# A change to a kernel

A Trainium2 kernel in raw Bass for eight cores. Each change is traced through the code before it is run; then its result is given, and at the end why.

## The inputs

From the reference program:

~~~python
kernel_name = 'mk_macaron_d1_jaxref_1024_02a5f0'
def setup_inputs(seed: int = 0):
    np.random.seed(seed)
    _w = jnp.asarray
    def _L0_attn_setup():
        import jax, jax.numpy as jnp
        import numpy as np
        D_MODEL = 1024
        N_HEADS = 16
        HEAD_DIM = D_MODEL // N_HEADS
        key = jax.random.key(seed)
        ks = jax.random.split(key, 9)
        B, T = (2, 2048)
        s = 1.0 / np.sqrt(D_MODEL)
        x = jax.random.normal(ks[0], (B, T, D_MODEL), dtype=jnp.float32)
        Wq = jax.random.uniform(ks[1], (D_MODEL, D_MODEL), jnp.float32, -s, s)
        bq = jax.random.uniform(ks[2], (D_MODEL,), jnp.float32, -s, s)
        Wk = jax.random.uniform(ks[3], (D_MODEL, D_MODEL), jnp.float32, -s, s)
        bk = jax.random.uniform(ks[4], (D_MODEL,), jnp.float32, -s, s)
        Wv = jax.random.uniform(ks[5], (D_MODEL, D_MODEL), jnp.float32, -s, s)
        bv = jax.random.uniform(ks[6], (D_MODEL,), jnp.float32, -s, s)
        Wp = jax.random.uniform(ks[7], (D_MODEL, D_MODEL), jnp.float32, -s, s)
        bp = jax.random.uniform(ks[8], (D_MODEL,), jnp.float32, -s, s)
        return {'x': x, 'Wq': Wq, 'bq': bq, 'Wk': Wk, 'bk': bk, 'Wv': Wv, 'bv': bv, 'Wp': Wp, 'bp': bp}
    _L0_attn_in = _L0_attn_setup()
    def _L0_ffn_setup():
        import jax, jax.numpy as jnp
        import numpy as np
        E = 8
        K = 2
        D = 1024
        B, N = (4, 4096)
        DC = 512
        key = jax.random.key(seed)
        ks = jax.random.split(key, 6)
        x = jax.random.normal(ks[0], (B, N, D), jnp.float32)
        cond = jax.random.normal(ks[1], (B, N, DC), jnp.float32)
        mask = jnp.ones((B, N), jnp.float32)
        W_shared = jax.random.normal(ks[2], (D, D), jnp.float32) * 0.02
        W_expert = jax.random.normal(ks[3], (D, D), jnp.float32) * 0.02
        W_gate = jax.random.normal(ks[4], (D, E - 1), jnp.float32) * 0.02
        bias = jnp.zeros((D,), jnp.float32)
        return dict(x=x, cond=cond, mask=mask, W_shared=W_shared, W_expert=W_expert, W_gate=W_gate, bias=bias)
    _L0_ffn_in = _L0_ffn_setup()
    _d = {
        "L0_attn_x": _L0_attn_in["x"],
        "L0_attn_Wq": _L0_attn_in["Wq"],
        "L0_attn_bq": _L0_attn_in["bq"],
        "L0_attn_Wk": _L0_attn_in["Wk"],
        "L0_attn_bk": _L0_attn_in["bk"],
        "L0_attn_Wv": _L0_attn_in["Wv"],
        "L0_attn_bv": _L0_attn_in["bv"],
        "L0_attn_Wp": _L0_attn_in["Wp"],
        "L0_attn_bp": _L0_attn_in["bp"],
        "L0_ffn_cond": _L0_ffn_in["cond"],
        "L0_ffn_mask": _L0_ffn_in["mask"],
        "L0_ffn_W_shared": _L0_ffn_in["W_shared"],
        "L0_ffn_W_expert": _L0_ffn_in["W_expert"],
        "L0_ffn_W_gate": _L0_ffn_in["W_gate"],
        "L0_ffn_bias": _L0_ffn_in["bias"],
    }
    _x0 = _d["L0_attn_x"]
    _d["L0_attn_x"] = jax.random.normal(jax.random.fold_in(jax.random.key(seed), 1), (16, 2048, 1024), dtype=_x0.dtype)
    del _x0
    return _d
~~~

## The kernel

This version passes the check below. Parts that the changes do not touch are left out, as marked.

~~~python
import contextlib
import numpy as np
import concourse.bass as bass
import concourse.mybir as mybir
from concourse.bass_utils import run_bass_kernel_spmd
F32 = mybir.dt.float32
BF16 = mybir.dt.bfloat16
AF = mybir.ActivationFunctionType
ALU = mybir.AluOpType
AX = mybir.AxisListType
D = 1024
SEQ = 2048
NSEQ = 2
NCHUNK = 8
NTILE = 32
DCN = 8
HPN = 8
EPS = 1e-5
SCALE = 0.125
BOUND = -0.55 * SCALE
NXA = 6
NXC = 12
NXN = 4
NQK = 4
NVT = 3
NST = 6
QUADS = [(i // 4, i % 4, hp, j, i * HPN + hp) for i in range(NCHUNK) for hp in range(HPN)
         for j in range(0, 4 * (i % 4) + 4, 2)]
NQUAD = len(QUADS)
NUNIT = NCHUNK * HPN
START = [0] * (NUNIT + 1)
DIAG = [0] * (NQUAD + 1)
# ... lines 33 to 35 left out
LAG = 2
RING = 10240
LOC, PRED = [], []
for _u in range(NUNIT):
    _size = 512 + 1024 * (_u // HPN % 4 + 1)
    _best = None
    for _pos in [RING - _size, 0] + [e for _, e in LOC[-4:]]:
        if _pos + _size <= RING:
            _v = max([-1, _u - 4] + PRED[-1:] + [v for v in range(_u) if LOC[v][0] < _pos + _size and _pos < LOC[v][1]])
            if _best is None or _v < _best[0]:
                _best = (_v, _pos)
    LOC.append((_best[1], _best[1] + _size))
    PRED.append(_best[0])
def is_end(k):
    return 0 <= k < NQUAD and k + 1 == START[QUADS[k][4] + 1]
def is_diag(k):
    return 0 <= k < NQUAD and DIAG[k + 1] > DIAG[k]
def is_full(k):
    return 0 <= k < NQUAD and QUADS[k][3] < 4 * QUADS[k][1]
FULL = [0] * (NQUAD + 1)
for _k in range(NQUAD):
    FULL[_k + 1] = FULL[_k] + is_full(_k)
def is_first_diag(k):
    return is_diag(k) and not is_end(k)
QUSE = []
for _u in range(NUNIT):
    _c = _u // HPN % 4
    QUSE += [1 + sum(1 for _v in range(_u) if _v // HPN % 4)] * _c
def k_off(c, j):
    return max(0, j - 4 * c) * 128
WSLOT = [j % 14 for j in range(32)] + [4, 5, 6, 7, 8, 9, 0, 1] + [7, 8, 9, 8, 9, 9, 14, 15]
WUSE = [sum(WSLOT[i] == WSLOT[j] for i in range(j)) for j in range(48)]
WPREV = [max([-1] + [i for i in range(j) if WSLOT[i] == WSLOT[j]]) for j in range(48)]
ON_POOL = (17, 19, 21, 23)
def ffn_order(l, i):
    out = []
    for t in range(4):
        for h in range(2):
            out.append(("f", l, 4 * i + t, h))
        if t:
            out.append(("sx", l, 4 * i + t - 1))
    out.append(("sx", l, 4 * i + 3))
    return out
def qkv_order(i):
    return ([("q", i, hp) for hp in range(HPN)] + [("k", i, hp) for hp in range(HPN)]
            + [("v", 4 * i + t, h) for t in range(4) for h in range(2)])
def a_order():
    o = [("ld", n) for n in range(4)] + [("bl", 0)] + [("wl", j) for j in range(8)]
    o += [("ld", n) for n in range(4, 8)] + [("wl", j) for j in range(8, 14)]
    cast = list(range(16, 40))
    def one_cast():
        if cast:
            j = cast.pop(0)
            o.extend([("wc", j)] + [("wl", k) for k in range(40) if WPREV[k] == j])
    def ws(j):
        o.extend([("ws", j)] + [("wl", k) for k in range(40) if WPREV[k] == 2 * j or WPREV[k] == 2 * j + 1])
    o += [("br", 0), ("bb", 0, 0), ("bb", 0, 1), ("st", 0), ("rt", 0, 0), ("bc0", 0)]
    for n in range(4):
        if n < 3:
            o += [("st", n + 1), ("rt", 0, n + 1)]
        else:
            ws(0)
        o += [("a", 0, n), ("xf", 0, n), ("t", 0, n)]
    ws(1)
    o.append(("ga", 0, 0))
    o += [("pt", ("f", 0, n, 0), 4) for n in range(4)]
    ws(2)
    o += [("pt", ("f", 0, n, 0), 6) for n in range(4)]
    o.append(("gb", 0, 0))
    ws(3)
    o += [("br", 1), ("br", 2)]
    for n in range(4):
        o += [("st", n + 4), ("rt", 0, n + 4), ("a", 0, n + 4)]
        if n:
            o.append(("f", 0, n - 1, 0))
    ws(4)
    o.append(("xf", 0, 4))
    ws(5)
    o += [("xf", 0, 5), ("f", 0, 3, 0), ("t", 0, 4), ("t", 0, 5), ("xf", 0, 6), ("t", 0, 6), ("xf", 0, 7), ("t", 0, 7)]
    o += [("s1", n, 0) for n in range(4)] + [("ga", 0, 1)]
    o += [("bb", r, h) for r in (1, 2) for h in range(2)]
    o += [("gb", 0, 1)] + [("f", 0, n, 0) for n in range(4, 8)]
    o += [("pt", ("f", 0, n, 1), 4) for n in range(4)]
    ws(6)
    o += [("pt", ("f", 0, n, 1), 6) for n in range(4)]
    ws(7)
    for n in range(4):
        o += [("f", 0, n, 1), ("s1", n, 1), ("rt", 1, n)]
        one_cast()
        if n < 3:
            o.append(("a", 1, n))
            one_cast()
    o += [("f", 0, 4, 1), ("f", 0, 5, 1), ("t", 1, 0), ("t", 1, 1), ("a", 1, 3)]
    one_cast()
    o += [("f", 0, 6, 1), ("t", 1, 2), ("t", 1, 3), ("f", 0, 7, 1)]
    one_cast()
    for i in range(NCHUNK):
        aux = {k: [] for k in range(24)}
        if i == 0:
            for t in range(4):
                aux[t] += [("s1", 4 + t, 0), ("s1", 4 + t, 1)]
                aux[6 + t] += [("a", 1, 4 + t), ("t", 1, 4 + t)]
                aux[12 + t].append(("ld", 8 + t))
            aux[4].append(("r", 1, 1))
            for n in range(8):
                aux[2 + n].append(("sx", 0, n))
        elif i == 1:
            for t in range(4):
                aux[4 + t].append(("st", 8 + t))
                aux[9 + t] += [("a", 0, 8 + t), ("xf", 0, 8 + t), ("t", 0, 8 + t)]
            aux[8].append(("r", 0, 2))
            for t in range(2):
                aux[6 + t].append(("ld", 12 + t))
                aux[13 + t].append(("st", 12 + t))
            aux[14].append(("ga", 0, 2))
            aux[15].append(("gb", 0, 2))
        elif i < 7:
            aux[1].append(("r", 1, i + 1))
            for t in range(4):
                aux[2 + t] += [("a", 1, 4 * i + 4 + t), ("t", 1, 4 * i + 4 + t)]
        if 2 <= i < 6:
            for t in range(4):
                aux[4 + t].append(("ld", 4 * i + 8 + t))
                aux[8 + t].append(("st", 4 * i + 8 + t))
                aux[13 + t] += [("a", 0, 4 * i + 8 + t), ("xf", 0, 4 * i + 8 + t), ("t", 0, 4 * i + 8 + t)]
            aux[12].append(("r", 0, i + 2))
            aux[20].append(("ga", 0, i + 2))
            aux[22].append(("gb", 0, i + 2))
        if i == 2:
            aux[0] += [("wl", 40), ("wl", 41), ("wl", 42)]
            for t in range(3):
                aux[12 + 2 * t].append(("wc", 40 + t))
            aux[17] += [("wl", 43), ("wl", 44)]
        if i == 3:
            aux[8].append(("wc", 43))
            aux[10] += [("wc", 44), ("wl", 45)]
        if i == 4:
            aux[8].append(("wc", 45))
        if i == 6:
            aux[8] += [("wl", 46), ("wl", 47)]
            aux[18].append(("wc", 46))
            aux[20].append(("wc", 47))
# ... lines 178 to 261 left out
HEAVY = ("q", "k", "v", "f", "p")
DIRECT = NUNIT - 2
def loaded_by(i):
    return min(HPN * i + HPN, DIRECT) - 1
def step_cols(k):
    c, j = QUADS[k][1], QUADS[k][3]
    return [512 - k_off(c, j + m) for m in range(2)]
def valued(k):
    if k >= NQUAD:
        return [k - LAG]
    m = k - START[QUADS[k][4]]
    if m < 2:
        return [k - LAG] if k >= LAG else []
    return [] if m % 2 else [k - LAG, k - LAG + 1]
def scalar_work(k):
    w = sum(250 + 1.68 * n for n in step_cols(k)) if k < NQUAD else 0
    return w + 1230 * is_end(k - LAG)
def tensor_work(k):
    n = 0.42 * sum(step_cols(k)) if k < NQUAD else 0
    v = valued(k)
    d = [q for q in v if is_diag(q)]
    w = sum(216 * QUADS[q][1] for q in d if is_first_diag(q)) + sum(0.42 * sum(step_cols(q)) for q in d)
    return 240 + n + 120 * bool(v) + 0.42 * sum(sum(step_cols(q)) for q in v) + w
MATMUL = 213
NDC = 8
def make_order():
# ... lines 288 to 291 left out
    def loads():
        nonlocal loaded
        while loaded < NUNIT and START[loaded + 1] <= avail and START[PRED[loaded] + 1] <= max(0, k - LAG):
            out.append(("al", loaded))
            loaded += 1
    heavy = [e[0] in HEAVY for e in other]
    first = other.index(("v", 3, 1))
# ... lines 299 to 332 left out
    def store():
        u, left = stores.pop(0)
        if left > 2:
            out.append(("om", u))
        out.append(("os", u))
        stored.add(u)
    for n, e in enumerate(other):
# ... lines 340 to 345 left out
        if e[0] == "pt" or not heavy[n]:
            out.append(e)
            continue
        if n > first:
            p += 1
            hold -= 1
# ... lines 352 to 355 left out
            for m in range(NDC):
                free = NQUAD <= k < NQUAD + LAG or k < avail and (hold < 0 or k < before)
                if free and elapsed >= need and m not in (1, NDC - 1):
                    if m:
                        out.append(("pt", e, m))
                    step()
                elapsed += MATMUL
# ... lines 363 to 373 left out
        store()
    return out
ORDER = make_order()
def by_dma(e):
    return e[0] == "t" and (e[1], e[2] // 4) not in ((0, 0), (0, 1), (1, 0), (2, NCHUNK - 1))
SHARED = {}
EARLY = [0] * 8
_uses = [0] * 8
_banks = (5, 6, 7, 0, 1, 2, 3, 4)
_turn = 0
for _e in ORDER:
    if _e[0] == "pt":
        _e = _e[1]
    if _e == ("qd", 0):
        EARLY = list(_uses)
        _banks = (5, 6, 7)
    elif _e == ("oe", NUNIT - 1):
        _banks = (5, 6, 7, 0, 1, 2, 3, 4)
    if _e[0] == "qd":
        for _q in valued(_e[1]):
            if is_first_diag(_q):
                _e = ("bc", QUADS[_q][4])
    if _e[0] in ("bb", "t", "ga", "f", "q", "k", "v", "n", "b2", "bc", "p") and not by_dma(_e) and _e not in SHARED:
        _b = _banks[_turn % len(_banks)]
        _turn += 1
        SHARED[_e] = (_b, _uses[_b])
        _uses[_b] += 1
ATTENDED = {_e for _e in ORDER[ORDER.index(("oe", NUNIT - 1)):] if _e in SHARED}
ON_DVE = {("t", 0, 4), ("t", 0, 5)} | {("t", 1, _n) for _n in range(4)}
ON_ACT = {("a", 0, _n) for _n in range(4, 8)} | {("a", 1, _n) for _n in range(3)}
XNUSE = {}
for _e in ORDER:
    if _e[0] == "a":
        XNUSE[_e] = len(XNUSE)
XNENTRY = {v: k for k, v in XNUSE.items()}
TDMA = {}
for _e in ORDER:
    if by_dma(_e):
        _m = XNUSE[("a",) + _e[1:]] % NXN
        TDMA[_e] = (_m, 1 + sum(v[0] == _m for v in TDMA.values()))
RCOUNT = {}
_n = [0, 0, 0]
for _e in ORDER:
    if _e[0] in ("r", "rt"):
        _n[_e[1]] += 1
        for _t in range(4) if _e[0] == "r" else [_e[2]]:
            RCOUNT[_e[1], 4 * _e[2] + _t if _e[0] == "r" else _t] = _n[_e[1]]
def x_home(n):
    return (n, 0) if n < 8 else ((n - 8) % NXA, (n - 8) // NXA + 1)
def qk_n(i, hp, is_k):
    return 16 * i + 8 * is_k + hp
def build_program():
    nc = bass.Bass("TRN2", target_bir_lowering=False, dynamic_dma_scratch_size=4096)
    x_in = nc.dram_tensor("x", [NSEQ * SEQ, D], F32, kind="ExternalInput").ap()
    out = nc.dram_tensor("out", [NSEQ * SEQ, D], F32, kind="ExternalOutput").ap()
    wts = nc.dram_tensor("wts", [2, 4, 128, D], F32, kind="ExternalInput").ap()
    wte = nc.dram_tensor("wte", [2, 4, 128, D], F32, kind="ExternalInput").ap()
    wtq = nc.dram_tensor("wtq", [D, D], F32, kind="ExternalInput").ap()
    wtk = nc.dram_tensor("wtk", [D, D], F32, kind="ExternalInput").ap()
    wtv = nc.dram_tensor("wtv", [D, D], F32, kind="ExternalInput").ap()
    wtp = nc.dram_tensor("wtp", [D, D], F32, kind="ExternalInput").ap()
    wg = nc.dram_tensor("wg", [128, DCN, 7], F32, kind="ExternalInput").ap()
    b_q = nc.dram_tensor("b_q", [128, DCN], F32, kind="ExternalInput").ap()
    b_k = nc.dram_tensor("b_k", [128, DCN], F32, kind="ExternalInput").ap()
    b_v = nc.dram_tensor("b_v", [1, D], F32, kind="ExternalInput").ap()
    b_p = nc.dram_tensor("b_p", [1, D], F32, kind="ExternalInput").ap()
    b_f = nc.dram_tensor("b_f", [1, D], F32, kind="ExternalInput").ap()
    x1d = nc.dram_tensor("x1d", [NTILE, 128, D], F32, kind="Internal").ap()
    qd = nc.dram_tensor("qd", [NSEQ, HPN, 128, SEQ], BF16, kind="Internal").ap()
    kd = nc.dram_tensor("kd", [NSEQ, HPN, 128, SEQ], BF16, kind="Internal").ap()
    vd = nc.dram_tensor("vd", [NSEQ, HPN, 128, 16, 128], BF16, kind="Internal").ap()
    od = nc.dram_tensor("od", [NCHUNK, HPN, 128, 512], BF16, kind="Internal").ap()
    with contextlib.ExitStack() as st:
        def sb(name, shape, dt):
            return st.enter_context(nc.sbuf_tensor(name, shape, dt))
        def sem(name):
            return st.enter_context(nc.semaphore(name))
        WF = sb("WF", [128, DCN, D], BF16)
        WP = sb("WP", [128, DCN, D], BF16)
        WQKV = sb("WQKV", [128, 3, DCN, D], BF16)
        WGT = sb("WGT", [128, DCN, 7], BF16)
        WGS = sb("WGS", [128, DCN, 7], F32)
        BQ = sb("BQ", [128, DCN], F32)
        BK = sb("BK", [128, DCN], F32)
        BV = sb("BV", [128, D], BF16)
        BP = sb("BP", [128, D], BF16)
        BF = sb("BF", [128, D], BF16)
        TRI = sb("TRI", [128, 128], BF16)
        IDE = sb("IDE", [128, 128], BF16)
        ONES = sb("ONES", [128, 128], BF16)
        BD = sb("BD", [128, 2, 32], BF16)
        ATT = sb("ATT", [128, NST * 2 * D], BF16)
        PT = sb("PT", [128, 2, 4, 512], BF16)
        OS = sb("OS", [128, 2, 512], F32)
        PSB = sb("PSB", [128, 2, 512], BF16)
        QSB = sb("QSB", [128, 4, 2, 512], BF16)
        RR = sb("RR", [128, 2, 512], F32)
        OTT = sb("OTT", [128, 2, 512], BF16)
        XC = sb("XC", [128, NXA, D], F32)
        XN = sb("XN", [128, NXN, D], BF16)
        XT1 = sb("XT1", [128, DCN, 512], BF16)
        XT2 = sb("XT2", [128, 2, DCN, 512], BF16)
        QKS = sb("QKS", [128, NQK, 512], BF16)
        SQ = sb("SQ", [128, 8, 512], BF16)
        VST = sb("VST", [128, NVT, D], BF16)
        BNS = sb("BNS", [128, 8, 12], F32)
        MV = sb("MV", [128, 3, 2, 4, 2], F32)
        LV = sb("LV", [128, 3, 4], F32)
        RS = sb("RS", [128, 3, 2, 4], F32)
        NGM = sb("NGM", [128, 4], F32)
        NMR = sb("NMR", [128, 4], F32)
        GM = sb("GM", [128, 4], F32)
        GD = sb("GD", [128, 4, 8], F32)
        GE = sb("GE", [128, 4, 8], F32)
        G8 = sb("G8", [128, 4, 8], F32)
        GT = sb("GT", [128, 4], F32)
        GR = sb("GR", [128, 4], F32)
        GW = sb("GW", [128, 4, 2], F32)
        GG = sb("GG", [128, 2, 4], F32)
        NQN = sb("NQN", [128, 2, NCHUNK], F32)
        NM = sb("NM", [128, 1], F32)
        NV = sb("NV", [128, 1], F32)
        DG = sb("DG", [128, 128], BF16)
        MB = sb("MB", [128, NCHUNK, 4, 2], F32)
        PS = st.enter_context(nc.psum_tensor("PS", [128, 8, 512], F32))
        S_BANK, O_BANK = 0, 4
        XCC = WQKV[:, 1:3, :, :].bitcast(F32).rearrange("p a c f -> p (a c) f").rearrange(
            "p (n m) f -> p n (m f)", n=8)
        XP = PT[:, :, :, :].bitcast(F32).rearrange("p a b f -> p a (b f)")
        STG = ATT[:, :].bitcast(F32).rearrange("p (n f) -> p n f", n=NST)
        STP = WP[:, :, :].bitcast(F32).rearrange("p c f -> p (c f)").rearrange("p (n f) -> p n f", n=4)
        STV = WQKV[:, 2, :, :].bitcast(F32).rearrange("p c f -> p (c f)").rearrange("p (n f) -> p n f", n=4)
        ROWS = [RR[0:1, :, :].rearrange("p c f -> p (c f)"), OS[0:1, :, :].rearrange("p c f -> p (c f)"),
                SQ[0:1, 0:4, :].bitcast(F32).rearrange("p c f -> p (c f)")]
        CASTS = [PSB[0:1, :, :].rearrange("p c f -> p (c f)"), OTT[0:1, :, :].rearrange("p c f -> p (c f)"),
                 VST[0:1, 2, :]]
        BROAD = [BF, BV, BP]
        def piece(j):
            b = WSLOT[j]
            if b < NST:
                return STG[:, b, :]
            if b >= 14:
                return XC[:, b - 14, :]
            return STP[:, b - 6, :] if b < 10 else STV[:, b - 10, :]
        def xt(l, i):
            if l == 0 and i != 1:
                return XT1[:, :, :]
            return XT2[:, i % 2, :, :]
        def xtile(l, n):
            b = x_home(n)[0] if l < 2 else n % NXC
            if b < NXA:
                return XC[:, b, :]
            return XP[:, b - NXA, :] if l < 2 else XCC[:, b - NXA, :]
        def otc(i):
            return XT1[:, :, :] if i % 2 == 0 else WQKV[:, 0, :, 0:512]
        def qtile(u):
            return ATT[:, LOC[u][0]:LOC[u][0] + 512]
        def ktile(u):
            return ATT[:, LOC[u][0] + 512:(LOC[u][0] + LOC[u][1] + 512) // 2]
        def vtile(u):
            return ATT[:, (LOC[u][0] + LOC[u][1] + 512) // 2:LOC[u][1]]
        def ptile(k):
            if k % 3 < 2:
                return PT[:, k % 3, :, :]
            return ATT[:, RING:RING + 2048].rearrange("p (a f) -> p a f", a=4)
        def diagonal(p, off):
            q = p[:, :, off:off + 128].rearrange("p (m h) f -> p m h f", h=2)
            a = [list(d) for d in q.ap]
            a[1][0] += 128
            return bass.AP(tensor=q.tensor, offset=q.offset, ap=a)
        def sbank(e):
            return PS[:, SHARED[e][0], :]
# ... lines 546 to 567 left out
        v_ch = sem("v_chain")
        v_ws = sem("v_wsum")
        g_ws = sem("g_wsum")
        v_s = [sem("v_stats%d" % l) for l in range(3)]
        v_a = [sem("v_apply%d" % l) for l in range(3)]
        v_mk = sem("v_mask")
        v_ps = sem("v_pairsum")
        v_oe = sem("v_oevac")
        v_qs = sem("v_quadsum")
        v_dg = sem("v_diag")
        a_ch = sem("a_chain")
        a_wc = sem("a_wcast")
        a_br = sem("a_brow")
        a_r = [sem("a_rstd%d" % l) for l in range(3)]
        a_ge = sem("a_gate")
        a_ex = sem("a_exp")
        a_rc = sem("a_recip")
        g_b = [sem("g_bias0"), sem("g_biasp"), sem("g_bias2")]
        g_sq = sem("g_square")
        g_ot = sem("g_ot")
        g_wc = sem("g_wcast")
        def filled(e, entry):
            b, m = SHARED[entry]
            e.wait_ge(p_sh[b], m + 1)
        def read_out(e, entry):
            b, m = SHARED[entry]
            e.wait_ge(r_sh[b], m + 1)
        def transposed(e, entry):
            if entry in TDMA:
                b, m = TDMA[entry]
                e.wait_ge(d_t[b], 16 * m)
            else:
                read_out(e, entry)
        def attended(e, k):
            u = QUADS[k][4]
            if is_end(k):
                filled(e, ("bc", u))
            else:
                e.wait_ge(p_pv, k + 1 - u)
        def was_filled(instr, entry):
            instr.then_inc(p_sh[SHARED[entry][0]], 1)
        def was_read(instr, entry):
            instr.then_inc(r_sh[SHARED[entry][0]], 1)
        def old_tile_free(e, entry):
            l, n = entry[1], entry[2]
            i, t = divmod(n, 4)
            if t == 0 and l == 0 and i > 1:
                filled(e, ("f", 0, n - 1, 1))
            if t == 0 and l == 1 and i == 1:
                filled(e, ("f", 0, 7, 1))
            if t == 0 and l and i >= 2:
                filled(e, ("v", 4 * (i - 2) + 3, 1) if l == 1 else ("f", 1, 4 * (i - 2) + 3, 1))
            if t == 0 and l == 2 and i < 2:
                filled(e, ("v", NTILE - 1, 1))
            return xt(l, i)[:, :, t * 128:(t + 1) * 128]
        def summed(e, j):
            e.wait_ge(v_ws, j + 1 - 2 * (j > 5) - (j - 3) * (3 < j < 6))
            if j > 3:
                e.wait_ge(g_ws, min(2, j - 3))
        def sum_pieces(e, j):
            h, m = divmod(j, 4)
            a, b = 2 * j, 2 * j + 1
            for p in (a, b):
                e.wait_ge(d_wl[WSLOT[p]], 16 * (WUSE[p] + 1))
            return e.tensor_tensor(WF[:, 2 * m:2 * m + 2, h * 512:(h + 1) * 512],
                                   piece(a).rearrange("p (c f) -> p c f", c=2),
                                   piece(b).rearrange("p (c f) -> p c f", c=2), ALU.add)
        def cast(e, j):
            m = sum(p <= j for p in ON_POOL)
            if j - 15 - m:
                e.wait_ge(a_wc, j - 15 - m)
            if m:
                e.wait_ge(g_wc, m)
        def cast_piece(e, j, copy):
            w, dc = divmod(j - 16, 8)
            dst = WP[:, dc, :] if w == 3 else WQKV[:, w, dc, :]
            if j == 32 or j >= 40:
                cast(e, j - 1)
            e.wait_ge(d_wl[WSLOT[j]], 16 * (WUSE[j] + 1))
            return copy(dst, piece(j))
        def normalised_tile(e, entry):
            l, n = entry[1], entry[2]
            r = XNUSE[entry]
            e.wait_ge(a_r[l], RCOUNT[l, n])
            if n and (entry in ON_ACT) != (("a", l, n - 1) in ON_ACT):
                e.wait_ge(v_a[l], n)
            if r >= NXN:
                old = ("t",) + XNENTRY[r - NXN][1:]
# ... lines 656 to 660 left out
        def store_qk(e, en):
            i, hp = en[1], en[2]
            m = qk_n(i, hp, en[0] == "k")
            dst = qd if en[0] == "q" else kd
            read_out(e, en)
            e.dma_start(out=dst[i // 4, hp, :, (i % 4) * 512:(i % 4 + 1) * 512],
                        in_=QKS[:, m % NQK, :]).then_inc(d_qk[m % NQK], 16)
        def store_v(e, en):
            m = en[1]
            read_out(e, ("v", m, 0))
            read_out(e, en)
            e.dma_start(out=vd[m // 16, :, :, m % 16, :].rearrange("h p f -> p h f"),
                        in_=VST[:, m % NVT, :].rearrange("p (h f) -> p h f", h=HPN)).then_inc(d_v[m % NVT], 16)
        def gpsimd_program(e):
            n = 0
            def const(instr):
                nonlocal n
                instr.then_inc(g_c, 1)
                n += 1
                e.wait_ge(g_c, n)
# ... lines 681 to 684 left out
            const(e.affine_select(out=IDE[:, :], in_=IDE[:, :], compare_op=ALU.not_equal,
                                  fill=1.0, base=0, pattern=[[-1, 128]], channel_multiplier=1))
            const(e.memset(ONES[:, :], 1.0))
            const(e.memset(BD[:, :, :], 0.0))
            for b in range(2):
                const(e.memset(BD[0:64, b, 2 * b:2 * b + 1], 1.0))
                const(e.memset(BD[64:128, b, 2 * b + 1:2 * b + 2], 1.0))
            const(e.memset(GE[:, :, :], 0.0))
            assert n == G_CONST
            def add_bias(x, b):
                for f in range(0, D, 256):
                    i = e.tensor_tensor(x[:, f:f + 256], x[:, f:f + 256], b[:, f:f + 256], ALU.add)
                return i
            for en in ORDER:
                if en[0] == "xf":
                    l, m = en[1], en[2]
                    read_out(e, ("bb", 0, 0))
                    read_out(e, ("bb", 0, 1))
                    e.wait_ge(v_a[l], m + 1)
                    add_bias(xtile(l, m), BF).then_inc(g_b[l], 1)
                elif en[0] == "wc" and en[1] in ON_POOL:
                    cast_piece(e, en[1], e.tensor_copy).then_inc(g_wc, 1)
                elif en in (("ws", 4), ("ws", 5)):
                    sum_pieces(e, en[1]).then_inc(g_ws, 1)
                elif en[0] == "xb":
                    m = en[1]
                    read_out(e, ("bb", 2, 0))
                    read_out(e, ("bb", 2, 1))
                    e.wait_ge(d_xc[m % NXC], 16 * (m // NXC + 1))
                    add_bias(xtile(2, m), BP).then_inc(g_b[1], 1)
                elif en[0] in ("q", "k"):
                    m = qk_n(en[1], en[2], en[0] == "k")
                    read_out(e, en)
                    if m >= 8:
                        filled(e, ("n", (m // 8 - 1) % 2, (m // 8 - 1) // 2))
# ... lines 720 to 722 left out
                    for h in range(2):
                        f = slice(256 * h, 256 * h + 256)
                        i = e.tensor_tensor(SQ[:, m % 8, f], q[:, f], q[:, f], ALU.mult)
                    i.then_inc(g_sq, 1)
                elif en[0] == "om":
# ... lines 728 to 735 left out
                    for h in range(2):
                        f = slice(256 * h, 256 * h + 256)
                        m = e.tensor_tensor(to[:, f], OS[:, u % 2, f], RR[:, u % 2, f], ALU.mult)
                    m.then_inc(g_ot, 1)
        G_CONST = 11
        def sync_program(e):
            for en in ORDER:
                if en[0] == "wl" and en[1] < 48:
                    j = en[1]
                    if j < 16:
# ... lines 746 to 752 left out
                    if j >= 46:
                        e.wait_ge(d_x1[j - 46], 16 * (x_home(j - 20)[1] + 1))
                        e.wait_ge(v_a[1], j - 19)
                    if 0 <= prev < 16:
                        summed(e, prev // 2)
# ... lines 758 to 760 left out
                elif en[0] == "ld":
                    m = en[1]
                    b, use = x_home(m)
                    if use:
                        e.wait_ge(d_x1[b], 16 * use)
                        e.wait_ge(v_a[1], (m - 8 if use == 1 else m - NXA) + 1)
                    e.dma_start(out=xtile(0, m), in_=x_in[m * 128:(m + 1) * 128, :]).then_inc(d_xa[b], 16)
                elif en[0] == "sx":
                    l, m = en[1], en[2]
                    read_out(e, ("f", l, m, 0))
                    read_out(e, ("f", l, m, 1))
                    if l == 0:
                        e.dma_start(out=x1d[m], in_=xtile(0, m)).then_inc(d_x1[x_home(m)[0]], 16)
                    else:
                        e.dma_start(out=out[m * 128:(m + 1) * 128, :],
                                    in_=xtile(2, m)).then_inc(d_o[m % NXC], 16)
                elif en[0] == "k" and en[1] or en[0] == "q" and en[1] > 1:
                    store_qk(e, en)
# ... lines 779 to 799 left out
                elif en[0] == "t" and en in TDMA:
                    l, n = en[1], en[2]
                    x = old_tile_free(e, en)
                    e.wait_ge(v_a[l], n + 1)
                    e.dma_start_transpose(out=x, in_=XN[:, XNUSE[("a", l, n)] % NXN, :]).then_inc(
                        d_t[TDMA[en][0]], 16)
# ... lines 806 to 821 left out
                elif en[0] == "xl":
# ... lines 823 to 827 left out
                    if m < NXA:
                        e.wait_ge(d_x1[m], 16 * 5)
                        e.wait_ge(v_a[1], NTILE)
                    elif m < NXC:
                        filled(e, ("v", NTILE - 1, 1))
                    else:
                        e.wait_ge(d_o[m % NXC], 16 * (m // NXC))
                    e.dma_start(out=xtile(2, m), in_=x1d[m]).then_inc(d_xc[m % NXC], 16)
            for b in range(NXC):
                e.wait_ge(d_o[b], 16 * ((NTILE - 1 - b) // NXC + 1))
        def tensor_program(e):
            e.wait_ge(g_c, G_CONST)
            after = set()
            def bank_free(en):
                b, m = SHARED[en]
                if m:
                    e.wait_ge(r_sh[b], m)
                if en in ATTENDED and b < S_BANK + 4 and b not in after:
                    e.wait_ge(a_ex, 2 * NQUAD)
                elif en in ATTENDED and b == O_BANK and b not in after:
                    e.wait_ge(v_oe, NUNIT)
                if en in ATTENDED:
                    after.add(b)
            def scores(k):
# ... lines 852 to 855 left out
                for m in range(2):
# ... lines 857 to 867 left out
                    i.then_inc(p_qk, 1)
            def values(k):
                s, c, hp, j, u = QUADS[k]
                end = 4 * c + 3
                vv = vtile(u)
                e.wait_ge(a_ex, 2 * k + 2)
                if is_diag(k):
                    e.wait_ge(v_mk, DIAG[k + 1])
                if j == 0:
                    if u:
                        e.wait_ge(v_oe, u)
                    else:
                        e.wait_ge(r_sh[O_BANK], EARLY[O_BANK])
                for m in range(2):
                    off = k_off(c, j + m)
                    v = (j + m) * 128
                    for g in range(4):
                        i = e.matmul(PS[32 * g:32 * g + 32, O_BANK, off:512],
                                     vv[:, v + 32 * g:v + 32 * g + 32], ptile(k)[:, 2 * m + g // 2, off:512],
                                     start=(j + m == 0), stop=(j + m == end))
                if is_full(k):
                    i.then_inc(p_pv, 1)
                elif is_end(k):
                    i.then_inc(p_ov, 1)
            def sums(k):
# ... lines 893 to 905 left out
                for m in range(2):
                    off = k_off(c, j + m)
                    for g in range(4):
                        i = e.matmul(bank[32 * g:32 * g + 32, off:512], ONES[:, 0:32],
                                     ptile(k)[:, 2 * m + g // 2, off:512],
                                     start=(first and c == 0 and m == 0), stop=(not first and m == 1))
                if first:
                    i.then_inc(p_pv, 1)
                else:
                    was_filled(i, ("bc", u))
            done = {}
            def product(en, upto):
                kind = en[0]
                begin = done.get(en, 0)
                done[en] = upto
                if not begin:
                    bank_free(en)
                if kind in ("q", "k"):
                    i, hp = en[1], en[2]
                    w = int(kind == "k")
                    if not begin and hp == 0:
                        for t in range(4):
                            transposed(e, ("t", 1, 4 * i + t))
                        if i == 0:
                            cast(e, 31 if w else 23)
                else:
                    n, h = en[-2], en[-1]
                    i, t = divmod(n, 4)
                if kind == "v" and n == 0 and h == 0 and not begin:
                    cast(e, 39)
                if kind == "p" and not begin:
                    if t == 0 and h == 0:
                        e.wait_ge(d_ol[i % 2], 16 * (i // 2 + 1))
                    if n == 0 and h == 0:
                        cast(e, 47)
                for dc in range(begin, upto):
                    if kind == "f":
                        if en[1] == 0 and n == 0 and dc % 2 == 0:
                            summed(e, 4 * h + dc // 2)
                        a = xt(2 * en[1], i)[:, dc, t * 128:(t + 1) * 128]
# ... lines 946 to 957 left out
                    m = e.matmul(sbank(en), a, b, start=(dc == 0), stop=(dc == DCN - 1))
                if upto == DCN:
                    was_filled(m, en)
            for en in ORDER:
                kind = en[0]
                if kind == "qd":
# ... lines 964 to 966 left out
                    for v in valued(k):
                        values(v)
                        if is_diag(v):
                            sums(v)
                elif kind == "pt":
                    product(en[1], en[2])
                elif kind in HEAVY:
                    product(en, DCN)
                elif kind == "t" and en not in TDMA:
                    l, n = en[1], en[2]
                    r = XNUSE[("a", l, n)] % NXN
                    bank_free(en)
                    e.wait_ge(v_a[l], n + 1)
                    pv = sbank(en).bitcast(BF16)
                    for dc in range(DCN):
# ... lines 982 to 1012 left out
                elif kind == "b2":
                    s = en[1]
                    bank_free(en)
                    e.wait_ge(v_dg, s + 1)
                    was_filled(e.matmul(sbank(en)[:, 0:128], ONES[:, :], DG[:, :], start=True, stop=True), en)
        def vector_program(e):
            nch = 0
            def step(instr):
                nonlocal nch
                instr.then_inc(v_ch, 1)
                nch += 1
                e.wait_ge(v_ch, nch)
            def half_stats(l, n, h):
                i, t = divmod(n, 4)
                b = n % 8
                m = e.bn_stats(BNS[:, b, 6 * h:6 * h + 6], xtile(l, n)[:, h * 512:(h + 1) * 512])
                if h:
                    step(m)
                    e.bn_aggr(MV[:, l, i % 2, t, :], BNS[:, b, :]).then_inc(v_s[l], 1)
            for en in ORDER:
                kind = en[0]
                if kind == "st":
                    n = en[1]
                    e.wait_ge(d_xa[x_home(n)[0]], 16 * (x_home(n)[1] + 1))
                    half_stats(0, n, 0)
                    half_stats(0, n, 1)
                elif kind == "bc0":
                    e.wait_ge(d_g, 16)
                    e.tensor_copy(WGT[:, :, :], WGS[:, :, :]).then_inc(v_c, 1)
                elif kind == "s1":
                    read_out(e, ("f", 0) + en[1:])
                    half_stats(1, en[1], en[2])
                elif kind == "ws" and en[1] not in (4, 5):
                    sum_pieces(e, en[1]).then_inc(v_ws, 1)
                elif kind == "t" and en in ON_DVE:
                    filled(e, en)
                    x = old_tile_free(e, en)
                    was_read(e.tensor_copy(x, sbank(en).bitcast(BF16).rearrange("p (c f) -> p c f", c=DCN)), en)
                elif kind == "a" and en not in ON_ACT:
                    l, n = en[1], en[2]
                    i, t = divmod(n, 4)
                    xn = normalised_tile(e, en)
                    e.tensor_scalar(xn, xtile(l, n), MV[:, l, i % 2, t, 0:1],
                                    RS[:, l, i % 2, t:t + 1], ALU.subtract, ALU.mult).then_inc(v_a[l], 1)
                elif kind == "ga":
                    l, i = en[1], en[2]
                    filled(e, en)
# ... lines 1060 to 1063 left out
                    was_read(i, en)
                elif kind == "gb":
                    e.wait_ge(a_ge, 8 * en[1] + en[2] + 1)
                    for t in range(4):
# ... lines 1068 to 1071 left out
                    step(e.reciprocal(GR[:, :], GT[:, :]))
                    step(e.scalar_tensor_tensor(GW[:, :, :], G8[:, :, 0:2], 0.5,
                                                GR[:, :].unsqueeze(2).broadcast_to([128, 4, 2]),
                                                ALU.mult, ALU.mult))
                    step(e.tensor_reduce(GG[:, en[2] % 2, :], GW[:, :, :], axis=AX.X, op=ALU.add))
                elif kind == "f":
                    l, n, h = en[1], en[2], en[3]
                    x = xtile(2 * l, n)[:, h * 512:(h + 1) * 512]
                    filled(e, en)
                    e.wait_ge(g_b[2 * l], n + 1)
                    i = e.scalar_tensor_tensor(x, sbank(en), GG[:, n // 4 % 2, n % 4:n % 4 + 1], x, ALU.mult, ALU.add)
                    was_read(i, en)
                    if l == 0 and n >= 8:
                        read_out(e, en)
                        half_stats(1, n, h)
                elif kind in ("q", "k"):
                    i, hp = en[1], en[2]
                    m = qk_n(i, hp, kind == "k")
                    if m == 0:
# ... lines 1091 to 1095 left out
                    bias = BQ if kind == "q" else BK
                    was_read(e.tensor_scalar(QKS[:, m % NQK, :], sbank(en), bias[:, hp:hp + 1], None, ALU.add), en)
                elif kind == "v":
                    n, h = en[1], en[2]
                    if n >= NVT and h == 0:
                        e.wait_ge(d_v[n % NVT], 16 * (n // NVT))
                    if n == 2 and h == 0:
                        read_out(e, ("bb", 2, 1))
                    if n == 0:
                        read_out(e, ("bb", 1, h))
                    filled(e, en)
                    was_read(e.tensor_tensor(VST[:, n % NVT, h * 512:(h + 1) * 512], sbank(en),
# ... lines 1108 to 1112 left out
                elif kind == "b1":
                    i = en[1]
                    read_out(e, ("n", 1, i))
                    step(e.tensor_reduce(NM[:, :], NQN[:, 1, i // 4 * 4:i + 1], axis=AX.X, op=ALU.max))
                    step(e.tensor_scalar(NV[:, :], NQN[:, 0, i:i + 1], NM[:, 0:1], BOUND, ALU.add, ALU.mult))
                    e.tensor_scalar(DG[:, :], IDE[:, :], NV[:, 0:1], None, ALU.mult).then_inc(v_dg, 1)
                elif kind == "b2":
                    filled(e, en)
# ... lines 1121 to 1155 left out
                elif kind == "p":
                    n, h = en[1], en[2]
                    x = xtile(2, n)[:, h * 512:(h + 1) * 512]
                    filled(e, en)
                    e.wait_ge(g_b[1], n + 1)
                    was_read(e.tensor_tensor(x, x, sbank(en), ALU.add), en)
                    read_out(e, en)
                    half_stats(2, n, h)
        def scalar_program(e):
            nch = 0
            def logarithm(en):
                u = en[1]
                filled(e, en)
                if u >= 2:
                    e.wait_ge(g_ot, u - 1)
                was_read(e.activation(RR[:, u % 2, :], sbank(en), AF.Ln), en)
            for en in ORDER:
# ... lines 1173 to 1196 left out
                elif en in ON_ACT:
# ... lines 1198 to 1200 left out
                    e.activation(xn, xtile(l, n), AF.Identity, bias=NMR[:, t:t + 1],
                                 scale=RS[:, l, i % 2, t:t + 1]).then_inc(v_a[l], 1)
                elif kind == "k" and en[1] == 0 or kind == "q" and en[1] < 2:
                    store_qk(e, en)
# ... lines 1205 to 1238 left out
                elif kind == "qd" and en[1] < NQUAD:
# ... lines 1240 to 1243 left out
                    for m in range(2):
                        off = k_off(c, j + m)
                        e.wait_ge(p_qk, 2 * k + m + 1)
                        if k == 0:
                            e.wait_ge(v_a[1], 8)
                            e.wait_ge(d_x1[6], 16)
                            e.wait_ge(d_x1[7], 16)
# ... lines 1251 to 1266 left out
        EPSC = EPS
# ... lines 1268 to 1274 left out
_NC_CACHE = {}
def _get_nc():
    if "nc" not in _NC_CACHE:
        _NC_CACHE["nc"] = build_program()
    return _NC_CACHE["nc"]
# ... lines 1280 to 1291 left out
    for nm, key in (("b_q", "L0_attn_bq"), ("b_k", "L0_attn_bk")):
        common[nm] = np.ascontiguousarray(np.asarray(weights[key], dtype=np.float32).reshape(DCN, 128).T)
    for nm, key in (("b_v", "L0_attn_bv"),
                    ("b_p", "L0_attn_bp"), ("b_f", "L0_ffn_bias")):
# ... lines 1296 to 1305 left out
def kernel(**inputs):
    return run_sharded(inputs["L0_attn_x"], inputs)
~~~

## The check

Each version is built for the chip and then run in the instruction-level simulator with its race detector on. The run must end, and the outputs must be finite and agree with the reference within bounds. A version can fail by a data race, a semaphore race, a deadlock, NaN or inf, wrong values, a read of memory that it has not written, or a refusal by the build. The simulator fills memory that was never written with NaN and refuses most reads of bytes that still belong to an earlier tile. The race detector takes semaphore waits and drains, with what follows from them, as order. Queue order serves between TensorE's matmuls and transposes, except in the row-tile case below; on another engine it does not order a compute instruction's write after an earlier compute instruction's read, whatever the distance. It also counts as data races, when nothing orders them, two engines on one PSUM bank and 32-partition quadrant, reads included; two matmuls from different row tiles of one tiling mode into one bank and quadrant; and two Pool instructions in which different Q7 cores both read or both write the same 16 partitions, the cores being counted from each operand's start partition. A wait on an engine's compute instruction covers its earlier compute instructions. Most reads of SBUF or PSUM bytes last written under another tensor's name are refused, padding included.

## Change 1, to the kernel above

~~~diff
--- before.py
+++ after.py
@@ -67,6 +67,7 @@
 WUSE = [sum(WSLOT[i] == WSLOT[j] for i in range(j)) for j in range(48)]
 WPREV = [max([-1] + [i for i in range(j) if WSLOT[i] == WSLOT[j]]) for j in range(48)]
 ON_POOL = (17, 19, 21, 23)
+SUM_ON_POOL = (0, 1, 5)
 def ffn_order(l, i):
     out = []
     for t in range(4):
@@ -80,8 +81,8 @@
     return ([("q", i, hp) for hp in range(HPN)] + [("k", i, hp) for hp in range(HPN)]
             + [("v", 4 * i + t, h) for t in range(4) for h in range(2)])
 def a_order():
-    o = [("ld", n) for n in range(4)] + [("bl", 0)] + [("wl", j) for j in range(8)]
-    o += [("ld", n) for n in range(4, 8)] + [("wl", j) for j in range(8, 14)]
+    o = [("ld", n) for n in range(4)] + [("bl", 0), ("wl", 0), ("wl", 1), ("ld", 4), ("ld", 5), ("wl", 2), ("wl", 3)]
+    o += [("ld", 6), ("ld", 7)] + [("wl", j) for j in range(4, 14)]
     cast = list(range(16, 40))
     def one_cast():
         if cast:
@@ -89,45 +90,61 @@
             o.extend([("wc", j)] + [("wl", k) for k in range(40) if WPREV[k] == j])
     def ws(j):
         o.extend([("ws", j)] + [("wl", k) for k in range(40) if WPREV[k] == 2 * j or WPREV[k] == 2 * j + 1])
-    o += [("br", 0), ("bb", 0, 0), ("bb", 0, 1), ("st", 0), ("rt", 0, 0), ("bc0", 0)]
-    for n in range(4):
-        if n < 3:
-            o += [("st", n + 1), ("rt", 0, n + 1)]
-        else:
-            ws(0)
-        o += [("a", 0, n), ("xf", 0, n), ("t", 0, n)]
+    def some(tiles, h, upto):
+        o.extend(("pt", ("f", 0, n, h), upto) for n in tiles)
+    def normed(n):
+        if n < 7:
+            o.extend([("st", n + 1), ("rt", 0, n + 1)])
+        o.extend([("a", 0, n), ("xh", n, 0), ("t", 0, n)])
+    first, second = range(4), range(4, 8)
+    o += [("br", 0), ("bb", 0, 0), ("bb", 0, 1), ("st", 0), ("rt", 0, 0)]
+    normed(0)
+    normed(1)
+    o.append(("bc0", 0))
+    ws(0)
+    normed(2)
+    normed(3)
+    o.append(("ga", 0, 0))
+    some(first, 0, 2)
+    normed(4)
     ws(1)
-    o.append(("ga", 0, 0))
-    o += [("pt", ("f", 0, n, 0), 4) for n in range(4)]
+    o.append(("gb", 0, 0))
+    normed(5)
+    some(first, 0, 4)
+    some((4, 5), 0, 4)
+    normed(6)
+    normed(7)
     ws(2)
-    o += [("pt", ("f", 0, n, 0), 6) for n in range(4)]
-    o.append(("gb", 0, 0))
+    o += [("ga", 0, 1), ("br", 1), ("br", 2)]
+    some((6, 7), 0, 4)
+    some(range(8), 0, 6)
     ws(3)
-    o += [("br", 1), ("br", 2)]
-    for n in range(4):
-        o += [("st", n + 4), ("rt", 0, n + 4), ("a", 0, n + 4)]
-        if n:
-            o.append(("f", 0, n - 1, 0))
+    o.append(("gb", 0, 1))
+    o += [("f", 0, n, 0) for n in range(4)]
+    o += [("xh", n, 1) for n in range(2)]
     ws(4)
-    o.append(("xf", 0, 4))
+    o += [("f", 0, n, 0) for n in range(4, 8)]
+    some(first, 1, 2)
     ws(5)
-    o += [("xf", 0, 5), ("f", 0, 3, 0), ("t", 0, 4), ("t", 0, 5), ("xf", 0, 6), ("t", 0, 6), ("xf", 0, 7), ("t", 0, 7)]
-    o += [("s1", n, 0) for n in range(4)] + [("ga", 0, 1)]
-    o += [("bb", r, h) for r in (1, 2) for h in range(2)]
-    o += [("gb", 0, 1)] + [("f", 0, n, 0) for n in range(4, 8)]
-    o += [("pt", ("f", 0, n, 1), 4) for n in range(4)]
+    o += [("xh", n, 1) for n in range(2, 8)]
+    o += [("s1", n, 0) for n in range(4)]
+    some(first, 1, 4)
+    some(second, 1, 4)
     ws(6)
-    o += [("pt", ("f", 0, n, 1), 6) for n in range(4)]
+    some(first, 1, 6)
+    some(second, 1, 6)
     ws(7)
     for n in range(4):
         o += [("f", 0, n, 1), ("s1", n, 1), ("rt", 1, n)]
-        one_cast()
         if n < 3:
             o.append(("a", 1, n))
-            one_cast()
+        one_cast()
     o += [("f", 0, 4, 1), ("f", 0, 5, 1), ("t", 1, 0), ("t", 1, 1), ("a", 1, 3)]
     one_cast()
-    o += [("f", 0, 6, 1), ("t", 1, 2), ("t", 1, 3), ("f", 0, 7, 1)]
+    one_cast()
+    o += [("f", 0, 6, 1), ("f", 0, 7, 1), ("t", 1, 2)] + [("bb", r, h) for r in (1, 2) for h in range(2)]
+    o.append(("t", 1, 3))
+    one_cast()
     one_cast()
     for i in range(NCHUNK):
         aux = {k: [] for k in range(24)}
@@ -135,10 +152,10 @@
             for t in range(4):
                 aux[t] += [("s1", 4 + t, 0), ("s1", 4 + t, 1)]
                 aux[6 + t] += [("a", 1, 4 + t), ("t", 1, 4 + t)]
-                aux[12 + t].append(("ld", 8 + t))
+                aux[20 + t].append(("ld", 8 + t))
             aux[4].append(("r", 1, 1))
             for n in range(8):
-                aux[2 + n].append(("sx", 0, n))
+                aux[10 + n].append(("sx", 0, n))
         elif i == 1:
             for t in range(4):
                 aux[4 + t].append(("st", 8 + t))
@@ -380,9 +397,11 @@
 EARLY = [0] * 8
 _uses = [0] * 8
 _banks = (5, 6, 7, 0, 1, 2, 3, 4)
-_turn = 0
-for _e in ORDER:
-    if _e[0] == "pt":
+_taken = {_b: _n - 8 for _n, _b in enumerate(_banks)}
+_held = {}
+for _n, _e in enumerate(ORDER):
+    _open = _e[0] == "pt"
+    if _open:
         _e = _e[1]
     if _e == ("qd", 0):
         EARLY = list(_uses)
@@ -393,14 +412,19 @@
         for _q in valued(_e[1]):
             if is_first_diag(_q):
                 _e = ("bc", QUADS[_q][4])
+                _open = True
     if _e[0] in ("bb", "t", "ga", "f", "q", "k", "v", "n", "b2", "bc", "p") and not by_dma(_e) and _e not in SHARED:
-        _b = _banks[_turn % len(_banks)]
-        _turn += 1
+        _b = min((b for b in _banks if b not in _held.values()), key=lambda b: _taken[b])
+        _taken[_b] = _n
         SHARED[_e] = (_b, _uses[_b])
         _uses[_b] += 1
+    if _open:
+        _held[_e] = SHARED[_e][0]
+    else:
+        _held.pop(_e, None)
 ATTENDED = {_e for _e in ORDER[ORDER.index(("oe", NUNIT - 1)):] if _e in SHARED}
-ON_DVE = {("t", 0, 4), ("t", 0, 5)} | {("t", 1, _n) for _n in range(4)}
-ON_ACT = {("a", 0, _n) for _n in range(4, 8)} | {("a", 1, _n) for _n in range(3)}
+ON_DVE = {("t", 0, 5), ("t", 0, 7)} | {("t", 1, _n) for _n in range(4)}
+ON_ACT = {("a", 0, _n) for _n in range(1, 8, 2)} | {("a", 1, _n) for _n in range(3)}
 XNUSE = {}
 for _e in ORDER:
     if _e[0] == "a":
@@ -583,6 +607,7 @@
         a_ex = sem("a_exp")
         a_rc = sem("a_recip")
         g_b = [sem("g_bias0"), sem("g_biasp"), sem("g_bias2")]
+        g_bh = [sem("g_biashalf0"), sem("g_biashalf1")]
         g_sq = sem("g_square")
         g_ot = sem("g_ot")
         g_wc = sem("g_wcast")
@@ -621,9 +646,11 @@
                 filled(e, ("v", NTILE - 1, 1))
             return xt(l, i)[:, :, t * 128:(t + 1) * 128]
         def summed(e, j):
-            e.wait_ge(v_ws, j + 1 - 2 * (j > 5) - (j - 3) * (3 < j < 6))
-            if j > 3:
-                e.wait_ge(g_ws, min(2, j - 3))
+            m = sum(p <= j for p in SUM_ON_POOL)
+            if j + 1 - m:
+                e.wait_ge(v_ws, j + 1 - m)
+            if m:
+                e.wait_ge(g_ws, m)
         def sum_pieces(e, j):
             h, m = divmod(j, 4)
             a, b = 2 * j, 2 * j + 1
@@ -691,8 +718,8 @@
                 const(e.memset(BD[64:128, b, 2 * b + 1:2 * b + 2], 1.0))
             const(e.memset(GE[:, :, :], 0.0))
             assert n == G_CONST
-            def add_bias(x, b):
-                for f in range(0, D, 256):
+            def add_bias(x, b, columns=D):
+                for f in range(0, columns, 256):
                     i = e.tensor_tensor(x[:, f:f + 256], x[:, f:f + 256], b[:, f:f + 256], ALU.add)
                 return i
             for en in ORDER:
@@ -702,9 +729,15 @@
                     read_out(e, ("bb", 0, 1))
                     e.wait_ge(v_a[l], m + 1)
                     add_bias(xtile(l, m), BF).then_inc(g_b[l], 1)
+                elif en[0] == "xh":
+                    m, h = en[1], en[2]
+                    f = slice(512 * h, 512 * h + 512)
+                    read_out(e, ("bb", 0, h))
+                    e.wait_ge(v_a[0], m + 1)
+                    add_bias(xtile(0, m)[:, f], BF[:, f], 512).then_inc(g_bh[h], 1)
                 elif en[0] == "wc" and en[1] in ON_POOL:
                     cast_piece(e, en[1], e.tensor_copy).then_inc(g_wc, 1)
-                elif en in (("ws", 4), ("ws", 5)):
+                elif en[0] == "ws" and en[1] in SUM_ON_POOL:
                     sum_pieces(e, en[1]).then_inc(g_ws, 1)
                 elif en[0] == "xb":
                     m = en[1]
@@ -1042,7 +1075,7 @@
                 elif kind == "s1":
                     read_out(e, ("f", 0) + en[1:])
                     half_stats(1, en[1], en[2])
-                elif kind == "ws" and en[1] not in (4, 5):
+                elif kind == "ws" and en[1] not in SUM_ON_POOL:
                     sum_pieces(e, en[1]).then_inc(v_ws, 1)
                 elif kind == "t" and en in ON_DVE:
                     filled(e, en)
@@ -1078,7 +1111,10 @@
                     l, n, h = en[1], en[2], en[3]
                     x = xtile(2 * l, n)[:, h * 512:(h + 1) * 512]
                     filled(e, en)
-                    e.wait_ge(g_b[2 * l], n + 1)
+                    if l == 0 and n < 8:
+                        e.wait_ge(g_bh[h], n + 1)
+                    else:
+                        e.wait_ge(g_b[2 * l], n + 1 if l else n - 7)
                     i = e.scalar_tensor_tensor(x, sbank(en), GG[:, n // 4 % 2, n % 4:n % 4 + 1], x, ALU.mult, ALU.add)
                     was_read(i, en)
                     if l == 0 and n >= 8:
~~~

### Trace

1. The diff in order.
   - `SUM_ON_POOL = (0, 1, 5)`: which engine adds each WF piece; semaphores v_ws and g_ws.
   - `a_order` head: the `wl` and `ld` issue order on the sync queue.
   - `a_order` body: `xf` for tiles 0..7 becomes two `xh` halves. All eight tiles are normalised early, and `pt` pieces of f(0,4..7) are started early. The `bb` 1 and 2 entries move later, and there is one cast fewer.
   - chunk 0 `aux`: `ld` 8..11 move to slots 20..23, `sx` 0..7 to slots 10..17.
   - bank choice: round robin becomes least recently taken among banks not held.
   - `ON_DVE` and `ON_ACT`: evacuator of t(0,*) and engine of a(0,*); v_a[0].
   - `g_bh`, `summed`, `add_bias(columns)`, the `xh` branch, the two `ws` conditions, and the DVE `f` wait.

2. `summed`, by hand. j=0: m=1, v_ws count 0 is skipped, g_ws≥1. j=1: g_ws≥2 only. j=2: v_ws≥1, g_ws≥2. j=4: v_ws≥3, g_ws≥2. j=5: v_ws≥3, g_ws≥3. j=7: v_ws≥5, g_ws≥3. DVE adds 2,3,4,6,7 and Pool adds 0,1,5, in that order. The counts agree. Pool operands are SBUF only (`piece`, `WF`) and start at partition 0, so each core keeps its own 16 partitions.

3. Weight loads. WPREV[14]=0 and WPREV[15]=1, so `ws(0)` emits wl 14 and 15 for sum 7; `ws(7)` frees them for 28 and 29. Every `wl` follows the `ws` that frees its slot. The printed casts before chunk 0 number 4+2+2=8, that is 16..23, which meets q(0,0)'s `cast(e, 31 if w else 23)`. The later `one_cast` calls are left out; nothing is concluded about them.

4. v_a[0] with ACT on odd tiles and DVE on even ones. Could increments from two engines interleave? `(entry in ON_ACT) != (("a", l, n - 1) in ON_ACT)` is true for n=1..8, so each apply waits for v_a[0]≥n. Increments are strictly ordered. NMR[:, 1] is read by a(0,1) and may be rewritten for tile 5. DVE's a(0,2) waited for v_a≥2 before st 5, whose completion `rt` 5 must need; the exact `rt` lines are left out. Nothing points to a fault here.

5. Bias halves. `xh` n,0 waits for v_a[0]≥n+1, so the applies that read x are finished. DVE's `f` waits `g_bh[h], n + 1`; Pool emits n=0..7 for each h in order. For n=8, `n - 7` is 1, the first remaining `xf`. These counts close.

6. Banks. Start order 5,6,7,0,1,2,3,4. bb(0,0)=5, bb(0,1)=6, t(0,0)=7, t(0,1)=0, t(0,2)=1, t(0,3)=2, ga(0,0)=3. Then f(0,0,0)=4, f(0,1,0)=5, f(0,2,0)=6, f(0,3,0)=7, all held. t(0,4)=0, t(0,5)=1. f(0,4,0)=2 and f(0,5,0)=3, held. t(0,6)=0, t(0,7)=1, ga(0,1)=0. f(0,6,0)=1, f(0,7,0)=0. Eight are held at the worst, and no allocation comes before the finals release them, so `min` never meets an empty set. A group left open keeps its bank to itself, so no `start` clears another group's bits.

7. The early products. The new order holds `normed(5)`, `some(first, 0, 4)`, `some((4, 5), 0, 4)`, `normed(6)`, `normed(7)`, `ws(2)`, `("ga", 0, 1)`. Thus f(0,4,0) and f(0,5,0) start before ga(0,1). They read `xt(2 * en[1], i)[:, dc, t * 128:(t + 1) * 128]`, that is xt(0,1)=XT2[:,1], columns 0..127 and 128..255. Those bytes are written by the evacuations of t(0,4) (not in `ON_DVE`; its reader's lines are left out) and t(0,5) (DVE: `was_read(e.tensor_copy(x, ...), en)`). What makes TensorE wait for those copies?

8. The printed part of `product` for kind "f": `bank_free(en)`; the else branch computes n, h, i, t; then `summed` only for n == 0. The `transposed` call stands only under `if kind in ("q", "k")`. The whole stretch before the dc loop is printed and holds no wait on r_sh of t(0,4) or t(0,5). After `a = ...`, twelve lines are left out; they have to choose b for f and both operands for q/k, v and p. A wait could in principle sit there, but the printed pattern puts waits ahead of the operands. The body of TensorE's `ga`, also left out, needs the transposed tiles itself. In the earlier order ga(0,0) preceded every f(0,0..3,*) and ga(0,1) every f(0,4..7,*), so a wait there would have covered f.

9. Could another wait cover it? f(0,4,0) takes bank 2, use 1: `r_sh[2]≥1` is the read of t(0,3). f(0,5,0) takes bank 3, use 1: `r_sh[3]≥1` is DVE's read of ga(0,0), which DVE does before t(0,5). t(0,5) takes bank 1: it waits for the reader of t(0,2). The pieces of f(0,0..3,0) up to 4 wait through `summed(1)` for g_ws≥2, a Pool add of WF that waits for d_wl and follows only `xh` on Pool. None of these implies the copy of t(0,4) or of t(0,5). ga(0,0) is of the other chunk and precedes both transposes.

10. So the moving of f(0,4,0) leaves, on the printed lines, a TensorE read of XT2[:,1] beside the evacuation that writes it. TensorE's queue order covers its own transposes into PSUM, but not the copy by another engine. The Trainium architecture page states that engines synchronise only through semaphores. Around 16 matmuls of delay may let the copy land in time, so values may be right; the detector counts order, not time. If the copy were late, the first matmul would read unwritten NaN bytes instead.

11. The opposite case: if the unseen lines held a wait for all four tiles of the chunk, f(0,4,0) would block TensorE before t(0,6), a deadlock. A wait for its own tile alone would pass. Neither is printed.

12. Remaining places. f(0,6,0) and f(0,7,0) follow ga(0,1). `sx` 6 and 7 at slots 16 and 17 precede qd 0, since steps begin after `first = other.index(("v", 3, 1))`, so ACT's waits on d_x1[6] and d_x1[7] can be met. `ld` 8 at slot 20 follows `sx` 0 at slot 10. VST slot 2, which CASTS[2] uses, is guarded by `read_out(e, ("bb", 2, 1))` at v n == 2. CASTS[1] in OTT has no printed reader before the later moved `bb` 1, and the writers of OTT come with units after qd 0.

13. Weighing. Counts, banks and bias halves close. The one place not closed is f(0,4,0) and f(0,5,0) ahead of ga(0,1), with no printed wait on the evacuations. It rests partly on twelve lines left out, though their room is largely taken by operand choices. The forecast is a data race on XT2 between TensorE's reads and the copies of t(0,4) and t(0,5).

Verdict before the run: it fails with a data race (chance of passing: 32 in 100).

### Result

The version failed with a data race.

~~~text
RaceCondition: Single-core race (core 0)
WRITE(XT2) without proper synchronization with prior op READ(XT2) which is PE instruction #103, but this WRITE is only synchronized with PE instructions through #90.
Prior Instruction I-171 :  PE Matmult out=[dt.float32@PS_set+1536:[[4096, 128], [1, 512]]] in=[dt.bfloat16@WF_set:[[8192, 128], [1, 512]], dt.bfloat16@XT2_set+4224:[[8192, 128], [1, 128]]] start_tensor_calc=True stop_tensor_calc=False tile_size=(128, 128) tile_position=(0, 0) 
Current Instruction I-11244 : DVE TensorCopy out=[dt.bfloat16@XT2_set+4224:[[8192, 128], [512, 8], [1, 128]]] in=[dt.bfloat16@PS_set+1024:[[8192, 128], [1, 1024]]]  update:S[r_sh1]++1
~~~

## Trying a fix

Steps 7 to 10 found it. PE #103 is the first matmul of f(0,5,0), into bank 3 (PS+1536), reading XT2+4224. The DVE copy evacuates t(0,5) from bank 1 there, ordered only after PE #90. Each early product needs its own tile's evacuation before its first read.

~~~diff
--- before.py
+++ after.py
@@ -965,4 +965,6 @@
                     n, h = en[-2], en[-1]
                     i, t = divmod(n, 4)
+                if kind == "f" and en[1] == 0 and i == 1 and h == 0 and not begin:
+                    transposed(e, ("t", 0, n))
                 if kind == "v" and n == 0 and h == 0 and not begin:
                     cast(e, 39)
~~~

The wait asks r_sh[0] for 2 before f(0,4,0) and r_sh[1] for 2 before f(0,5,0); both transposes precede these products, and neither waits for tiles 6 or 7, so no cycle appears. The next users of those banks wait for the same counts, so later increments are ordered. f(0,6,0) and f(0,7,0) gain harmless waits. The remaining risk is a second fault in the reordered start or in left-out lines that the first race hid. Chance of passing: 82 in 100.

The patched version passed the check.

The pass confirms that f(0,5,0) now waits for the copy of t(0,5); no chip ran the patched version. It cures the fault and keeps the early starts. The waits for tiles 6 and 7 are likely spare, as is tile 4's if t(0,4)'s copy, in left-out lines, is on ACT: "Each early product needs its own tile's evacuation" holds, but tile 4's was then already ordered. No run tested them apart.

## Why change 1 failed

The deciding rule, that engines order only through semaphores, is on the Trainium skill's architecture page. Before the change, the first product of f(0,4..7,0) came after ga(0,1) on TensorE, whose left-out transpose waits likely protected it. A chip could be harmed: a matmul overtaking the copy multiplies old bytes (not run).

The trace in hindsight. Steps 7 to 9 decided it, naming f(0,5,0) and the DVE copy of t(0,5); step 8 rested partly on left-out lines of `product`.

Step 3, "Every `wl` follows the `ws` that frees its slot": wl 30 has WPREV 16 and follows `wc` 16.

Step 9, "follows only `xh` on Pool": `ws` 0 and the constants precede too. "None of these implies the copy of t(0,4)" omits t(0,5)'s wait `v_a[l], n + 1`, met by a(0,5) on ACT. If t(0,4)'s left-out evacuation is on ACT, that wait likely covers it, so step 10's unordered read by f(0,4,0) and step 13's t(0,4) half are likely wrong.

Step 10, "Around 16 matmuls of delay", fits f(0,4,0), which follows t(0,4) by 8 transposes and 8 products; f(0,5,0), the one reported, has 12 products between. Its read came first, so the copy was not in time.

To carry over. When a product is moved ahead of another TensorE entry that reads the same transposed tile, check that some wait which TensorE meets before the product, its own or an earlier entry's, still covers that tile's evacuation: the old cover may have stood in the entry it overtook.
